# A change to a kernel

A Trainium2 kernel in raw Bass. Each change is traced through the code before it is run; then its result is given, and at the end why.

## The inputs

From the reference program:

~~~python
kernel_name = 'mk_gnn_preln_d4_gnn_r16_9c8155'
~~~

The reference program's inputs, by name, type and shape:

~~~text
x: float32 [3125, 64]
src: int32 [100000]
dst: int32 [100000]
edge_attr_64: float32 [100000, 64]
L0_gnn_W: float32 [8, 64, 64]
L0_gnn_a: float32 [8, 128, 1]
L0_gnn_merge_kernel: float32 [512, 64]
L1_gnn_w1_l: float32 [64, 64]
L1_gnn_b1: float32 [64]
L1_gnn_w1_r: float32 [64, 64]
L1_gnn_w2_l: float32 [64, 64]
L1_gnn_b2: float32 [64]
L1_gnn_w2_r: float32 [64, 64]
L2_gnn_W: float32 [64, 128]
L2_gnn_b: float32 [64]
L3_gnn_W_att: float32 [64, 512]
L3_gnn_att_src: float32 [8, 64]
L3_gnn_att_dst: float32 [8, 64]
L3_gnn_bias_att: float32 [64]
L3_gnn_W1: float32 [64, 128]
L3_gnn_b1: float32 [128]
L3_gnn_W2: float32 [128, 64]
L3_gnn_b2: float32 [64]
L3_gnn_ln1_g: float32 [64]
L3_gnn_ln1_b: float32 [64]
L3_gnn_ln2_g: float32 [64]
L3_gnn_ln2_b: float32 [64]
~~~

## The kernel

This version passes the check below. Parts that the changes do not touch are left out, as marked.

~~~python
import math
from contextlib import ExitStack
import concourse.bass as bass
from concourse import mybir
from concourse.bass import OrderedEngineSet
F32 = mybir.dt.float32
BF16 = mybir.dt.bfloat16
F16 = mybir.dt.float16
I32 = mybir.dt.int32
ALU = mybir.AluOpType
ACT = mybir.ActivationFunctionType
AX = mybir.AxisListType
N, E, F, H = 3125, 100000, 64, 8
P = 125
W = N // P
T = 4
U = 8
G = E // (P * T)
ROWS = 100
EACH = E // ROWS
HALVES = EACH // (P * T)
HF = H * F
D = 25
V = N // D
KV = G + V - 1
UV = 12
CW = 26 * D
FAR = 1.0e30
AT_ONCE = 2
HELD = 4
EARLY = 2
WIDE = 112
BATCH = 16
DEEP = 6
TILE = 128
TILES = (E + TILE - 1) // TILE
LAST = E - (TILES - 1) * TILE
TB = (TILES + TILE - 1) // TILE
RING = 12
PACK = 16
BLK = 128
J = 16
NW = W * BLK // J
STEPS3 = TILES + NW - 1
KJ = -(-STEPS3 // PACK) * PACK
STEPS = 4
GROUP = 4
AHEAD = 16
# ... lines 49 to 54 stand in the diff
PAIR = 2
IN_BANK = 4
ZS = 6
RAWS = 4
LOWEST = math.exp(-4.0)
PART = 64
NP = -(-TILES // PART)
RING3 = 320
R3 = F + 1 + H
E_PAD = TILES * TILE
STEPS2 = TILES + W - 1
KT = -(-STEPS2 // PACK) * PACK
class Own:
    def __init__(self, eng, sem):
        self.eng, self.sem, self.n = eng, sem, 0
    def __call__(self, instruction):
        self.n += 1
        instruction.then_inc(self.sem, 1)
        self.eng.wait_ge(self.sem, self.n)
def rounds(nc, eng, step, load, steps, u):
    last = steps // u - 1
    def one_round(q):
        if load:
            values = load(q)
            for j in range(u):
                step(q, j, values[j])
        else:
            for j in range(u):
                step(q, j)
    one_round(0)
    with nc.Fori(1, last, 1, engines=OrderedEngineSet([eng.engine]), hint_back_edge=True) as q:
        one_round(q)
    one_round(last)
def early(q, j, n):
    return isinstance(q, int) and q == 0 and j < n
def over(ap, shape):
    return ap.to_broadcast(list(shape))
class SharedSems:
    def __init__(self, nc, stack, n):
        self.nc, self.used = nc, 0
        self.all = [stack.enter_context(nc.semaphore(f"shared{i}")) for i in range(n)]
        assert [x.num for x in self.all] == list(range(self.all[0].num, self.all[0].num + n))
    def reset(self):
        if self.used:
            first = self.all[0].num
            self.nc.all_engine_barrier(sems_to_clear=range(first, first + self.used))
        self.used = 0
    def take(self):
        self.used += 1
        return self.all[self.used - 1]
class Scope:
    def __init__(self, nc, stack, tag, shared=None):
        self.nc, self.stack, self.tag, self.shared = nc, stack, tag, shared
        if shared:
            shared.reset()
    def sb(self, name, shape, dt=F32):
        return self.stack.enter_context(self.nc.sbuf_tensor(f"{self.tag}_{name}", shape, dt))
    def ps(self, name, shape=(128, 512)):
        return self.stack.enter_context(self.nc.psum_tensor(f"{self.tag}_{name}", list(shape), F32))
# ... lines 114 to 117 left out
    def pool_dma_sems(self, name, n):
        return [self.stack.enter_context(self.nc.semaphore(f"{self.tag}_{name}{i}")) for i in range(n)]
# ... lines 120 to 124 left out
class Unpack:
# ... lines 126 to 137 left out
    def place(self, k, window, ring):
        low, high = max(0, k - self.count + 1) // ring, min(k, TILES - 1) // ring
# ... lines 140 to 170 left out
def set_up(nc, m, io):
    with ExitStack() as stack:
# ... lines 173 to 193 left out
        def _(pool):
# ... lines 195 to 197 left out
            own(g.affine_select(out=m.ident[:, :], in_=m.ident[:, :], compare_op=ALU.not_equal, fill=1.0,
                                base=0, pattern=[[-1, 128]], channel_multiplier=1))
            own(g.memset(m.ones[:, :], 1.0))
            own(g.affine_select(out=m.upto[:, :], in_=m.ones[:, :], compare_op=ALU.is_ge, fill=0.0,
                                base=0, pattern=[[1, 128]], channel_multiplier=-1))
            own(g.iota(ints[:, :], pattern=[[1, P]], base=0, channel_multiplier=0))
            own(g.iota(step_ints[:, :], pattern=[[1, KT]], base=0, channel_multiplier=0))
            g.iota(group_ints[:, :], pattern=[[1, HALVES]], base=0, channel_multiplier=HALVES).then_inc(iota_made, 1)
# ... lines 206 to 475 left out
def attend(nc, m, tag):
    blocks = [(p, w0, n) for p in range(0, H, PAIR) for w0, n in BLOCKS]
    steps = [(b, w) for b in range(len(blocks)) for w in range(W)]
    with ExitStack() as stack:
# ... lines 480 to 498 left out
        heads_ready, inv_ready, shared, gathered, kept = (
            s.sem(n) for n in ("heads_ready", "inv_ready", "shared", "gathered", "kept"))
# ... lines 501 to 532 left out
        def _(pool):
# ... lines 534 to 538 left out
            def gather(b):
                p, w0, n = blocks[b]
                here = m.gathered[:, w0:w0 + n, :]
                pool.wait_ge(shared, b + 1)
                if p == 0:
                    g.tensor_tensor(here, share[:, 0, 0:n, :], share[:, 1, 0:n, :], ALU.add).then_inc(gathered, 1)
# ... lines 545 to 547 left out
                g.tensor_tensor(here, here, share[:, 1, 0:n, :], ALU.add).then_inc(gathered, 1)
# ... lines 549 to 559 left out
        def _(dve):
# ... lines 561 to 583 left out
            def divide(b):
# ... lines 585 to 591 left out
                if b:
                    dve.wait_ge(gathered, b)
# ... lines 594 to 792 left out
class Tiles:
# ... lines 794 to 806 left out
    def used(self, b):
        return min(TILE, TILES - TILE * b)
    def gpsimd(self, pool):
# ... lines 810 to 812 left out
        g.iota(self.index_i[:, :], pattern=[[TILE, TB]], base=0, channel_multiplier=1).then_inc(self.cleared, 1)
# ... lines 814 to 846 left out
            nc, o = self.nc, b % 4 * TILE
            nc.tensor.transpose(self.src_ps[:, b // 4, o:o + TILE], self.src_f[:, b, :], self.m.ident[:, :])
        for c in range(2):
            for b in range(TB):
                n = self.used(b)
                last = nc.tensor.matmul(self.ps[:, c, 0:KT // 2], self.m.ones[0:n, :],
                                        self.done[b][0:n, c * (KT // 2):(c + 1) * (KT // 2)],
                                        start=(b == 0), stop=(b == TB - 1))
        last.then_inc(self.from_pe, 1)
    def select(self, dve):
        v, m, own = self.nc.vector, self.m, self.own
        dve.wait_ge(self.from_pe, 1)
        own(v.tensor_copy(m.tile_src[:, 0:TB * TILE].rearrange("p (b t) -> p b t", t=TILE)[:, 0:4, :],
                          self.src_ps[:, 0, :].rearrange("p (b t) -> p b t", t=TILE)))
        own(v.tensor_copy(m.tile_src[:, 4 * TILE:TB * TILE], self.src_ps[:, 1, 0:(TB - 4) * TILE]))
        halves = self.tile_f[:, :].rearrange("p (c k) -> p c k", c=2)
        own(v.tensor_scalar(halves, self.ps[:, :, 0:KT // 2], float(TILES - 1), None, ALU.min))
        own(v.tensor_tensor(self.window_f[:, :], m.tile_iota[:, :], self.tile_f[:, :], ALU.subtract))
        for b in range(TB):
            own(v.tensor_scalar(self.done[b][:, :], self.tile_f[:, :], self.index[:, b:b + 1], None, ALU.is_equal))
        keep_windows(v, self.window_f, m.tile_words).then_inc(self.to_pe, 1)
    def pick_keys(self, pe):
        nc = self.nc
        pe.wait_ge(self.to_pe, 2)
        for c in range(2):
            for b in range(TB):
                n = self.used(b)
                last = nc.tensor.matmul(self.ps[:, c, 0:KT // 2], self.key[0:n, b, :],
                                        self.done[b][0:n, c * (KT // 2):(c + 1) * (KT // 2)],
                                        start=(b == 0), stop=(b == TB - 1))
        last.then_inc(self.from_pe, 1)
    def relate(self, dve):
        v = self.nc.vector
        dve.wait_ge(self.from_pe, 2)
        halves = (x.rearrange("p (c k) -> p c k", c=2) for x in (self.m.tile_rel[:, :], self.window_f[:, :]))
        rel, window = halves
        self.own(v.scalar_tensor_tensor(rel, window, -float(P), self.ps[:, :, 0:KT // 2], ALU.mult, ALU.add))
def tile_sum(nc, m, tag, edge_attr):
    rounds_n, batches = -(-STEPS2 // U), (TILES + U - 1) // U
    with ExitStack() as stack:
        s = Scope(nc, stack, tag, m.shared)
        rows = s.sb("rows", [TILE, RING, U, F])
        attr = s.sb("attr", [TILE, RING, U, F])
        hot = [s.sb(f"hot{i}", [TILE, U, P]) for i in range(4)]
        sum_ps = [s.ps(f"sum_ps{i}") for i in range(4)]
        hot_ready, msg_ready, sums_ready, acc_ready, zeroed = (
            s.sem(n) for n in ("hot_ready", "msg_ready", "sums_ready", "acc_ready", "zeroed"))
        attr_in = s.sems("attr_in", RING)
        rows_in = m.rows_in
        windows3 = Windows3(nc, s, m)
        block = stack.enter_context(nc.Block())
        def tiles_of(b):
            return min(U, TILES - U * b)
        def steps_of(r):
# ... lines 901 to 906 stand in the diff
                if b == RING:
                    windows3.load(sp)
                if b == 4 * RING:
                    windows3.fill(sp)
                if b >= RING:
                    sp.wait_ge(msg_ready, b - RING + 1)
                n = tiles_of(b)
                whole = n if b + 1 < batches else n - 1
                first = b * U * TILE
                sp.dma_start(attr[:, b % RING, 0:whole, :], edge_attr[first:first + whole * TILE, :].rearrange(
                    "(t e) f -> e t f", e=TILE)).then_inc(attr_in[b % RING], 16)
                if whole < n:
                    sp.dma_start(attr[0:LAST, b % RING, whole, :], edge_attr[E - LAST:E, :]).then_inc(attr_in[b % RING], 16)
        @block.gpsimd
        def _(pool):
            nc.gpsimd.memset(m.acc[:, :, 0:F], 0.0).then_inc(zeroed, 1)
            windows3.gpsimd(pool)
            for b in range(batches):
                if b >= RING:
# ... lines 926 to 931 stand in the diff
        @block.vector
        def _(dve):
            v, unpack = nc.vector, Unpack(nc, nc.vector, mybir.EngineType.DVE, m.tile_words, W)
            def one_hot(r):
                if r >= 4:
                    dve.wait_ge(sums_ready, r - 3)
                v.tensor_tensor(hot[r % 4][:, :, :], over(m.tile_rel[:, U * r:U * r + U].unsqueeze(2), (TILE, U, P)),
                                over(m.node_row[:, :].unsqueeze(1), (TILE, U, P)), ALU.is_equal).then_inc(hot_ready, 1)
            def messages(b):
                dve.wait_ge(rows_in[b % RING], m.rows_base[b % RING] + 16 * U * (b // RING) + 16 * tiles_of(b))
                dve.wait_ge(attr_in[b % RING], 16 * (b // RING + 1) + (16 if b + 1 == batches else 0))
                v.tensor_tensor(rows[:, b % RING, :, :], rows[:, b % RING, :, :], attr[:, b % RING, :, :],
                                ALU.mult).then_inc(msg_ready, 1)
            def accumulate(r):
                dve.wait_ge(sums_ready, r + 1)
                for k in steps_of(r):
                    window = unpack.window(k)
                    if k:
                        dve.wait_ge(acc_ready, k)
                    here, j = m.acc[:, bass.ds(window, 1), 0:F], k - U * r
                    v.tensor_tensor(here, here, sum_ps[r % 4][0:P, j * F:(j + 1) * F].unsqueeze(1),
                                    ALU.add).then_inc(acc_ready, 1)
            one_hot(0)
            messages(0)
            dve.wait_ge(zeroed, 1)
            for r in range(rounds_n):
                if r == 16:
                    windows3.find_finish(dve)
                if r == 20:
                    windows3.select(dve)
                if r == 24:
                    windows3.relate(dve)
                if r + 1 < rounds_n:
                    one_hot(r + 1)
                if r + 1 < batches:
                    messages(r + 1)
                accumulate(r)
        @block.tensor
        def _(pe):
            unpack = Unpack(nc, nc.tensor, mybir.EngineType.PE, m.tile_words, W)
            for r in range(rounds_n):
                if r == 17:
                    windows3.count_finished(pe)
                if r == 21:
                    windows3.pick_keys(pe)
                pe.wait_ge(hot_ready, r + 1)
                if r < batches:
                    pe.wait_ge(msg_ready, r + 1)
                if r >= 4:
                    pe.wait_ge(acc_ready, U * (r - 3))
                flat = rows[:, :, :, :].rearrange("p b t f -> p (b t) f")
                for k in steps_of(r):
                    j, place = k - U * r, unpack.place(k, unpack.window(k), U * RING)
# ... lines 985 to 988 left out
        for b in range(batches):
            m.rows_base[b % RING] += 16 * tiles_of(b)
# ... lines 991 to 1022 left out
def finish_layer0(nc, m):
    with ExitStack() as stack:
# ... lines 1025 to 1029 left out
        def _(dve):
            own, v = Own(dve, own_sem), nc.vector
            own(v.scalar_tensor_tensor(m.gathered[:, :, :], m.gathered[:, :, :], 0.2, m.gathered[:, :, :], ALU.mult, ALU.max))
            own(v.tensor_tensor(m.x[:, :, :], m.x[:, :, :], m.gathered[:, :, :], ALU.add))
# ... lines 1034 to 1097 left out
class Windows3:
# ... lines 1099 to 1121 left out
    def used(self, b):
        return min(TILE, TILES - TILE * b)
    def gpsimd(self, pool):
# ... lines 1125 to 1127 left out
        g.iota(self.index_i[:, :], pattern=[[TILE, TB]], base=0, channel_multiplier=1).then_inc(self.cleared, 1)
        g.iota(self.step_i[:, :], pattern=[[1, KJ]], base=0, channel_multiplier=0).then_inc(self.cleared, 1)
        g.iota(self.node_i[:, :], pattern=[[P, W]], base=0, channel_multiplier=1).then_inc(self.cleared, 1)
    def load(self, sp):
# ... lines 1132 to 1140 left out
        parts = PART * TILE * (NP - 1)
        left = TILES - PART * (NP - 1)
        sp.dma_start(m.first_tile[:, 0:NP - 1], m.dst[0:parts].rearrange("(q t e) -> t q e", t=PART, e=TILE)[:, :, 0],
# ... lines 1144 to 1146 left out
    def fill(self, sp):
        m = self.m
        sp.wait_ge(self.blanks, 1)
        sp.dma_start(m.firsts[0:E_PAD, :].rearrange("(p a c) h -> p a (c h)", p=TILE, c=46),
                     over(self.blank[:, :, :].rearrange("p c h -> p (c h)").unsqueeze(1), (TILE, TILES // 46, 46 * 2 * H))
# ... lines 1152 to 1160 left out
    def find_finish(self, dve):
# ... lines 1162 to 1181 left out
        for i in range(2):
            own(v.tensor_scalar(self.starts[:, 0, :, i], self.key[:, :, 0], m.ident[:, PART * i:PART * i + 1], None, ALU.mult))
            own(v.tensor_scalar(self.starts[:, 1, :, i], self.finish[:, :], m.ident[:, PART * i + PART - 1:PART * i + PART],
# ... lines 1185 to 1203 left out
    def select(self, dve):
# ... lines 1205 to 1207 left out
        own(v.tensor_scalar(halves, self.ps[:, :, 0:KJ // 2], float(TILES - 1), None, ALU.min))
# ... lines 1209 to 1221 left out
        before, inside = self.small[0:P, 64:64 + W], self.small[0:P, 128:128 + W]
# ... lines 1223 to 1322 left out
            for lo, hi in ((0, WIDE), (WIDE, P)):
                sp.dma_start(m.node_values[:, :].rearrange("(w p) c -> p w c", p=P)[lo:hi, :, :], m.values3[lo:hi, :, :]).then_inc(written, 16)
            sp.dma_start(m.node_loop[:, :].rearrange("(w p) h -> p w h", p=BLK), loop[:, :, :]).then_inc(written, 16)
            sp.wait_ge(copied, chunks)
            sp.dma_start(m.turned3[:, :], h_turned[:, :]).then_inc(written, 16)
            sp.wait_ge(written, 112)
        @block.gpsimd
        def _(pool):
            pool.wait_ge(values_ready, 1)
            for w in range(W):
                pool.indirect_dma_start(m.firsts[:, :], bass.IndirectOffsetOnAxis(ap=m.first_edge[:, w:w + 1], axis=0),
                                        m.values3[:, w, :], None).then_inc(m.scattered, 16)
def part_tiles(p):
    return min(PART, TILES - PART * p)
def attend3(nc, m):
    groups = -(-STEPS3 // STEPS)
    with ExitStack() as stack:
        s = Scope(nc, stack, "l3", m.shared)
        rows = s.sb("rows", [TILE, RING3, R3])
        att = s.sb("att", [TILE, RING3, H])
        hot = [s.sb(f"hot{i}", [TILE, STEPS, H, J]) for i in range(3)]
        step_att, here = s.sb("step_att", [TILE, AHEAD, STEPS, H]), s.sb("here", [TILE, HERE, J])
        factor = s.sb("factor", [TILE, KJ])
        key_i = [s.sb(f"key_i{i}", [PART, TILE], I32) for i in range(3)]
        key, same, gate = s.sb("key", [PART, TILE]), s.sb("same", [PART, TILE]), s.sb("gate", [PART, H * TILE + 1])
        of_values = m.values3[:, :, :].rearrange("p w c -> p (w c)")
        in_first, in_last = of_values[0:PART, 0:TILE], of_values[0:PART, TILE:2 * TILE]
        raw = s.sb("raw", [PART, TILE, 2 * H])
        z, top, spare = s.sb("z", [PART, H, TILE]), s.sb("top", [PART, H, TILE]), s.sb("spare", [TILE, H * TILE])
        near = spare[0:PART, :].rearrange("p (h e) -> p h e", h=H)
        loop_in, found = (spare[0:NW // 2, i * 2 * BLK:(i + 1) * 2 * BLK].rearrange("w (a j h) -> w a j h", a=2, h=H)
                          for i in range(2))
        loop_att = spare[0:NW // 2, 4 * BLK:6 * BLK].rearrange("w (a h j) -> w a h j", a=2, h=H)
        top_out = raw[:, 0:TILE // 2, :].rearrange("p e (a h) -> p (e a) h", a=2)
        pack = s.sb("pack", [PART, 4, H])
        first_last = s.sb("first_last", [PART, 2, H])
        last_keys, equal = s.sb("last_keys", [H, PART + 1]), s.sb("equal", [H, 2 * PART + 2])
        ends, ends_max = s.sb("ends", [H, 2 * PART + 1]), s.sb("ends_max", [H, 2 * PART + 1])
        change, shrink = s.sb("change", [H, 1]), s.sb("shrink", [H, 1])
        tile_first = s.sb("tile_first", [PART, NP, 2 * H])
        select = s.sb("select", [H, H, J])
        far_ps = s.ps("far_ps", (128, 2, 512))
        att_ps, small_ps = s.ps("att_ps"), s.ps("small_ps")
        sum_ps = [s.ps(f"sum_ps{i}") for i in range(4)]
        own_sem = s.sem("dve_step")
        first_in, firsts_in, found_in = s.pool_dma_sems("pool", 3)
        keys_in, keys_blank, raw_in, loops_in = s.sems("keys_in", 3), s.sem("keys_blank"), s.sem("raw_in"), s.sem("loops_in")
        keyed, top_begun, far_ready, packed = s.sem("keyed"), s.sem("top_begun"), s.sem("far_ready"), s.sem("packed")
        chained, change_ready, shrink_ready, ends_ready = (s.sem(n) for n in ("chained", "change_ready", "shrink_ready", "ends_ready"))
        back, top_ready, top_copied, top_written = (s.sem(n) for n in ("back", "top_ready", "top_copied", "top_written"))
        z_ready, exp_ready, att_turned, att_ready = (s.sem(n) for n in ("z_ready", "exp_ready", "att_turned", "att_ready"))
        hot_ready, sums_ready, acc_ready = (s.sem(n) for n in ("hot_ready", "sums_ready", "acc_ready"))
        here_ready, step_ready = s.sem("here_ready"), s.sem("step_ready")
        less_ready, loop_exp, loop_turned, select_ready = (s.sem(n) for n in ("less_ready", "loop_exp", "loop_turned", "select_ready"))
        rows_in, base = m.rows_in, list(m.rows_base)
# ... lines 1378 to 1383 stand in the diff
            return range(STEPS * g, min(STEPS * g + STEPS, STEPS3))
        def part_groups(p):
            return range(PART * p // STEPS, PART * (p + 1) // STEPS if p + 1 < NP else groups)
        @block.sync
        def _(sp):
            def load_keys(p):
                if p + 1 == NP:
                    sp.wait_ge(keys_blank, 1)
                elif p >= 2:
                    sp.wait_ge(keyed, p - 1)
                n, to = part_tiles(p), key_buffer(p)
                first = PART * TILE * p
                whole = n if p + 1 < NP else n - 1
                sp.dma_start(key_i[to][0:whole, :], m.dst[first:first + whole * TILE].rearrange("(t e) -> t e", e=TILE)
                             ).then_inc(keys_in[to], 16)
                if whole < n:
                    sp.dma_start(key_i[to][whole:n, 0:LAST], m.dst[E - LAST:E].rearrange("(t e) -> t e", t=1)
                                 ).then_inc(keys_in[to], 16)
            def load_raw(p):
                n, first = part_tiles(p), PART * TILE * p
                sp.dma_start(raw[0:n, :, :], m.firsts[first:first + n * TILE, :].rearrange("(t e) c -> t e c", e=TILE)
                             ).then_inc(raw_in, 16)
            load_keys(0)
            load_keys(1)
            sp.wait_ge(m.scattered, 16 * W)
            load_raw(0)
            for p in range(NP):
                if p + 2 < NP:
                    load_keys(p + 2)
                n, first = part_tiles(p), PART * TILE * p
                sp.wait_ge(top_copied, p + 1)
                sp.dma_start(m.reference[first:first + n * TILE, :].rearrange("(t e) h -> t e h", e=TILE), top_out[0:n]
                             ).then_inc(top_written, 16)
                sp.wait_ge(top_written, 16 * (p + 1))
                if p + 1 < NP:
                    load_raw(p + 1)
            sp.dma_start(spare[0:NW // 2, 0:2 * BLK].rearrange("w (a c) -> w a c", a=2),
                         m.node_loop.rearrange("(a w j) h -> w a (j h)", a=2, j=J)).then_inc(loops_in, 16)
        @block.gpsimd
        def _(pool):
            nc.gpsimd.memset(key_i[2][:, :], -1).then_inc(keys_blank, 1)
            def tile_firsts(p, landed):
                n = part_tiles(p)
                pool.indirect_dma_start(tile_first[0:n, p, :], None, m.node_values[:, :],
                                        bass.IndirectOffsetOnAxis(ap=m.first_tile[0:n, p:p + 1], axis=0)).then_inc(landed, 16)
            tile_firsts(0, first_in)
            for t in range(TILES):
                if t == PART:
                    for p in range(1, NP):
# ... lines 1433 to 1438 stand in the diff
            pool.wait_ge(top_written, 16 * NP)
            for c in range(2 * J):
                pool.indirect_dma_start(found[:, c // J, c % J, :], None, m.reference[:, :],
                                        bass.IndirectOffsetOnAxis(ap=m.found_index[:, c // J, c % J:c % J + 1], axis=0)
                                        ).then_inc(found_in, 16)
        @block.vector
        def _(dve):
            own, v = Own(dve, own_sem), nc.vector
            unpack = Unpack(nc, nc.vector, mybir.EngineType.DVE, m.words3, NW)
            def score(p):
                n = part_tiles(p)
                N_ = slice(0, n)
                dve.wait_ge(keys_in[key_buffer(p)], 16 * (p // 2 + 1) if p + 1 < NP else 32)
                v.tensor_copy(key[N_, :], key_i[key_buffer(p)][N_, :]).then_inc(keyed, 1)
                dve.wait_ge(keyed, p + 1)
                own(v.tensor_tensor(same[N_, 1:TILE], key[N_, 1:TILE], key[N_, 0:TILE - 1], ALU.is_equal))
                own(v.tensor_scalar(gate[N_, 0:H * TILE].rearrange("p (h e) -> p h e", h=H),
                                    over(same[N_, :].unsqueeze(1), (n, H, TILE)), -1.0, FAR, ALU.add, ALU.mult))
                dve.wait_ge(raw_in, 16 * (p + 1))
                if p == 0:
                    dve.wait_ge(first_in, 16)
                elif p == 1:
                    dve.wait_ge(firsts_in, 16 * (NP - 1))
                own(v.tensor_scalar(in_first[N_, :], key[N_, :], key[N_, 0:1], -FAR, ALU.not_equal, ALU.mult))
                own(v.tensor_scalar(in_last[N_, :], key[N_, :], key[N_, TILE - 1:TILE], -FAR, ALU.not_equal, ALU.mult))
                own(v.tensor_copy(raw[N_, 0, 0:H], tile_first[N_, p, 0:H]))
                for h in range(H):
                    last = v.tensor_tensor_scan(near[N_, h, :], same[N_, :], raw[N_, :, h], 0.0, ALU.mult, ALU.add)
                own(last)
                dve.wait_ge(far_ready, p + 1)
                far = far_ps[N_, :, :].rearrange("p c (h e) -> p (c h) e", e=TILE)
                own(v.tensor_tensor(z[N_, :, :], far, near[N_, :, :], ALU.add))
                own(v.scalar_tensor_tensor(z[N_, :, :], z[N_, :, :], 0.2, z[N_, :, :], ALU.mult, ALU.max))
                v.tensor_tensor(top[N_, :, :], z[N_, :, :], raw[N_, :, H:2 * H].rearrange("p e h -> p h e"),
                                ALU.max).then_inc(top_begun, 1)
                dve.wait_ge(top_begun, p + 1)
                flat_top, flat_near = top[N_, :, :].rearrange("p h e -> p (h e)"), spare[N_, :]
                own(v.tensor_tensor_scan(flat_near, gate[N_, 0:H * TILE], flat_top, -FAR, ALU.add, ALU.max))
                own(v.tensor_tensor_scan(flat_top[:, ::-1], gate[N_, 1:H * TILE + 1][:, ::-1], flat_near[:, ::-1], -FAR,
                                         ALU.add, ALU.max))
                v.tensor_copy(pack[N_, 0, :], top[N_, :, 0])
                v.tensor_copy(pack[N_, 1, :], top[N_, :, TILE - 1])
                v.tensor_copy(pack[N_, 2, :], over(key[N_, 0:1], (n, H)))
                v.tensor_copy(pack[N_, 3, :], over(key[N_, TILE - 1:TILE], (n, H))).then_inc(packed, 1)
            def join(p):
                n = part_tiles(p)
                dve.wait_ge(chained, p + 1)
                got = small_ps[0:H, 0:4 * PART].rearrange("p (a t) -> p a t", a=4)
                own(v.tensor_copy(last_keys[:, 1:n + 1], got[:, 3, 0:n]))
                v.tensor_tensor(equal[:, 1:2 * n:2], got[:, 2, 0:n], last_keys[:, 0:n], ALU.is_equal)
                v.tensor_tensor(equal[:, 2:2 * n + 1:2], got[:, 2, 0:n], last_keys[:, 1:n + 1], ALU.is_equal)
                v.tensor_copy(ends[:, 1:2 * n:2], got[:, 0, 0:n])
                own(v.tensor_copy(ends[:, 2:2 * n + 1:2], got[:, 1, 0:n]))
                own(v.tensor_scalar(equal[:, 1:2 * n + 1], equal[:, 1:2 * n + 1], -1.0, FAR, ALU.add, ALU.mult))
                own(v.memset(equal[:, 2 * n + 1:2 * n + 2], -FAR))
                own(v.tensor_tensor_scan(ends_max[:, 0:2 * n + 1], equal[:, 0:2 * n + 1], ends[:, 0:2 * n + 1], -FAR,
# ... lines 1495 to 1501 left out
            def settle(p):
                n = part_tiles(p)
                N_ = slice(0, n)
                dve.wait_ge(back, p + 1)
                own(v.tensor_copy(first_last[N_, :, :], small_ps[N_, 4 * PART:4 * PART + 2 * H].rearrange("p (a h) -> p a h", a=2)))
                own(v.tensor_copy(ends[:, 0:1], ends[:, 2 * n:2 * n + 1]))
                if p:
# ... lines 1509 to 1511 left out
                    own(v.scalar_tensor_tensor(factor[:, bass.ds(values[0], 1)], small_ps[:, 4 * PART + 2 * H:4 * PART + 2 * H + 1],
# ... lines 1513 to 1522 left out
            def build(g):
                if g >= 3:
                    dve.wait_ge(sums_ready, g - 2)
                o, n = STEPS * g % HERE, len(steps_of(g))
                if o == 0:
                    ahead = min(HERE, KJ - STEPS * g)
                    v.tensor_tensor(here[:, 0:ahead, :], over(m.rel3[:, STEPS * g:STEPS * g + ahead].unsqueeze(2), (TILE, ahead, J)),
                                    over(m.window_iota[:, :].unsqueeze(1), (TILE, ahead, J)), ALU.is_equal).then_inc(here_ready, 1)
                    dve.wait_ge(here_ready, STEPS * g // HERE + 1)
                dve.wait_ge(step_ready, g + 1)
                v.tensor_tensor(hot[g % 3][:, 0:n, :, :], over(here[:, o:o + n, :].unsqueeze(2), (TILE, n, H, J)),
                                over(step_att[:, g % AHEAD, 0:n, :].unsqueeze(3), (TILE, n, H, J)), ALU.mult).then_inc(hot_ready, 1)
            def accumulate(g):
                dve.wait_ge(sums_ready, g + 1)
                for k in steps_of(g):
                    i = k - STEPS * g
                    if k:
                        dve.wait_ge(acc_ready, k)
                    window = m.acc[:, bass.ds(unpack.window(k), 1), :].rearrange("p a f -> p (a f)")
                    v.scalar_tensor_tensor(window, window, factor[:, k:k + 1], sum_ps[g % 4][:, i * (F + 1):(i + 1) * (F + 1)],
                                           ALU.mult, ALU.add).then_inc(acc_ready, 1)
            own(v.memset(m.acc[:, :, :], 0.0))
            own(v.memset(factor[:, :], 1.0))
            own(v.memset(same[:, :], 0.0))
            own(v.memset(gate[:, H * TILE:H * TILE + 1], -FAR))
            own(v.memset(equal[:, 0:1], -FAR))
            own(v.memset(ends[:, 0:1], -FAR))
            own(v.memset(last_keys[:, 0:1], -1.0))
            v.tensor_copy(select[:, :, :], over(m.ident[0:H, 0:H].unsqueeze(2), (H, H, J))).then_inc(select_ready, 1)
            score(0)
            join(0)
            settle(0)
            for p in range(NP):
                for i, g in enumerate(part_groups(p)):
                    build(g)
                    if g >= 2:
                        accumulate(g - 2)
                    if p + 1 < NP and i == SCORED:
                        score(p + 1)
                    if p + 1 < NP and i == JOINED:
                        join(p + 1)
                    if p + 1 < NP and i == SETTLED:
                        settle(p + 1)
            for g in range(groups - 2, groups):
                accumulate(g)
            dve.wait_ge(loops_in, 16)
            dve.wait_ge(found_in, 16 * 2 * J)
            own(v.tensor_tensor(found[:, :, :, :], loop_in[:, :, :, :], found[:, :, :, :], ALU.subtract))
            v.tensor_scalar(found[:, :, :, :], found[:, :, :, :], 0.0, None, ALU.min).then_inc(less_ready, 1)
            dve.wait_ge(loop_turned, 1)
            own(v.tensor_copy(m.loop3[:, :], small_ps[:, 0:NW]))
        @block.tensor
        def _(pe):
            def turn_far(p):
                if p:
                    pe.wait_ge(z_ready, p)
                pe.wait_ge(*gathered(p))
                n, place = part_tiles(p), PART * p % RING3
                for h in range(H):
                    last = nc.tensor.transpose(far_ps[0:n, h // 4, h % 4 * TILE:(h % 4 + 1) * TILE],
                                               rows[:, place:place + n, F + 1 + h], m.ident[:, :])
                last.then_inc(far_ready, 1)
            def chain_ends(p):
                n = part_tiles(p)
                pe.wait_ge(packed, p + 1)
                for a in range(4):
                    last = nc.tensor.transpose(small_ps[0:H, a * PART:a * PART + n], pack[0:n, a, :], m.ident[0:n, 0:n])
                last.then_inc(chained, 1)
            def bring_back(p):
                n = part_tiles(p)
                pe.wait_ge(ends_ready, p + 1)
                for a in range(2):
                    nc.tensor.transpose(small_ps[0:n, 4 * PART + a * H:4 * PART + (a + 1) * H], ends[:, 1 + a:2 * n + a:2],
                                        m.ident[0:H, 0:H])
                pe.wait_ge(shrink_ready, p + 1)
                nc.tensor.matmul(small_ps[:, 4 * PART + 2 * H:4 * PART + 2 * H + 1], select[:, :, :].rearrange("p h j -> p (h j)"),
                                 shrink[:, :], start=True, stop=True).then_inc(back, 1)
            def turn_att(p):
                n = part_tiles(p)
                pe.wait_ge(exp_ready, p + 1)
                if p:
                    pe.wait_ge(att_ready, p)
                for h in range(H):
                    last = nc.tensor.transpose(att_ps[:, h * PART:h * PART + n], z[0:n, h, :], m.ident[0:n, 0:n])
                last.then_inc(att_turned, 1)
            def sums(g):
                pe.wait_ge(hot_ready, g + 1)
                if g >= 4:
                    pe.wait_ge(acc_ready, STEPS * (g - 3))
                for k in steps_of(g):
                    i, place = k - STEPS * g, unpack.place(k, unpack.window(k), RING3)
                    last = nc.tensor.matmul(sum_ps[g % 4][:, i * (F + 1):(i + 1) * (F + 1)],
                                            hot[g % 3][:, i, :, :].rearrange("p h j -> p (h j)"),
                                            rows[:, bass.ds(place, 1), 0:F + 1].rearrange("p a f -> p (a f)"),
                                            start=True, stop=True)
                last.then_inc(sums_ready, 1)
            unpack = Unpack(nc, nc.tensor, mybir.EngineType.PE, m.words3, NW)
            pe.wait_ge(select_ready, 1)
            turn_far(0)
            chain_ends(0)
            bring_back(0)
            turn_att(0)
            for p in range(NP):
                for i, g in enumerate(part_groups(p)):
                    sums(g)
                    if p + 1 < NP and i == SCORED:
                        turn_far(p + 1)
                        chain_ends(p + 1)
                    if p + 1 < NP and i == JOINED:
                        bring_back(p + 1)
                    if p + 1 < NP and i == SETTLED:
                        turn_att(p + 1)
            pe.wait_ge(loop_exp, 1)
            for a in range(2):
                last = nc.tensor.transpose(small_ps[:, a * (NW // 2):(a + 1) * (NW // 2)],
                                           loop_att[:, a, :, :].rearrange("w h j -> w (h j)"), m.ident[0:NW // 2, 0:NW // 2])
            last.then_inc(loop_turned, 1)
        @block.scalar
        def _(act):
            unpack = Unpack(nc, nc.scalar, mybir.EngineType.Activation, m.words3, NW)
            for p in range(NP):
                n = part_tiles(p)
                act.wait_ge(change_ready, p + 1)
                nc.scalar.activation(shrink[:, :], change[:, :], ACT.Exp).then_inc(shrink_ready, 1)
                act.wait_ge(z_ready, p + 1)
                nc.scalar.activation(z[0:n, :, :], z[0:n, :, :], ACT.Exp).then_inc(exp_ready, 1)
                nc.scalar.activation(top_out[0:n].rearrange("p e h -> p h e"), top[0:n, :, :], ACT.Copy).then_inc(top_copied, 1)
                act.wait_ge(att_turned, p + 1)
                place = PART * p % RING3
                nc.scalar.activation(att[:, place:place + n, :].rearrange("p t h -> p h t"),
                                     att_ps[:, :].rearrange("p (h t) -> p h t", h=H)[:, :, 0:n], ACT.Copy).then_inc(att_ready, 1)
                act.wait_ge(att_ready, p + 1)
                for g in part_groups(p):
                    if g >= AHEAD:
                        act.wait_ge(hot_ready, g - AHEAD + 1)
                    for k in steps_of(g):
                        place = unpack.place(k, unpack.window(k), RING3)
                        last = nc.scalar.activation(step_att[:, g % AHEAD, k - STEPS * g, :],
                                                    att[:, bass.ds(place, 1), :].rearrange("p a h -> p (a h)"), ACT.Copy)
                    last.then_inc(step_ready, 1)
            act.wait_ge(less_ready, 1)
            for a in range(2):
                last = nc.scalar.activation(loop_att[:, a, :, :], found[:, a, :, :].rearrange("w j h -> w h j"), ACT.Exp)
            last.then_inc(loop_exp, 1)
        for t in range(TILES):
            m.rows_base[t // PART % 4] += 16
def finish_layer3(nc, m, io, out):
    with ExitStack() as stack:
        s = Scope(nc, stack, "l3end", m.shared)
        norm_scratch(s)
        per = BLK // J
        cols = per * TILE
        groups = -(-W // GROUP)
        inv, less = s.sb("inv", [TILE, NW]), s.sb("less", [TILE, NW])
        less_turned = s.sb("less_turned", [NW // 2, 2, TILE])
        weights = [s.sb(f"weights{i}", [F, cols]) for i in range(WEIGHTS)]
        own_turned = s.sb("own_turned", [F, N + BLK - P])
        mine = [s.sb(f"mine{i}", [F, cols]) for i in range(2)]
        heads_in = [s.sb(f"heads_in{i}", [2 * F, H // 2, GROUP, BLK]) for i in range(2)]
        heads_sb = [s.sb(f"heads_sb{i}", [F, GROUP * BLK]) for i in range(2)]
        y = s.sb("y", [P, W, F])
        x1 = s.sb("x1", [P, W, F])
        x, h = s.sb("x", [P, W, F]), s.sb("h", [P, W, F])
        value, vectors = s.sb("value", [2 * F, H // 2, F]), s.sb("vectors", [P, 6 * F])
        ff1, ff1_b, ff2 = s.sb("ff1", [F, 2 * F]), s.sb("ff1_b", [2 * F, 1]), s.sb("ff2", [2 * F, F])
        hidden = s.sb("hidden", [2 * F, W * P])
        own_in, value_in, base_in, loaded = s.sem("own_in"), s.sem("value_in"), s.sem("base_in"), s.sem("loaded")
        ps_a = [s.ps(f"heads_t{i}", (128, 2, 512)) for i in range(2)]
        ps_h, ps_b = [s.ps(f"heads_ps{i}") for i in range(2)], [s.ps(f"back_ps{i}") for i in range(2)]
        dense1 = Dense(nc, s, m, ps_h, [ps_a[i // 2][:, i % 2, :] for i in range(4)], "ffn")
        own_sem, blank, turned = s.sem("dve_step"), s.sem("blank"), s.sem("heads_turned")
        less_ready, less_out, weights_out, weights_in = (
            s.sem("less_ready"), s.sem("less_out"), s.sem("weights_out"), s.sems("weights_in", WEIGHTS))
        less_copied, acc_ready, mine_ready, heads_ready = (
            s.sem(n) for n in ("less_copied", "acc_ready", "mine_ready", "heads_ready"))
        heads_done, heads_copied, heads_out, added = (
            s.sem(n) for n in ("heads_done", "heads_copied", "heads_out", "added"))
        ff_ready, ff_psum = s.sem("ff_ready"), s.sem("ff_psum")
        ff_out, result_ready, written = s.sem("ff_out"), s.sem("result_ready"), s.sem("written")
        block = stack.enter_context(nc.Block())
        bias_att, b2, g1, c1, g2, c2 = (vectors[:, i * F:(i + 1) * F] for i in range(6))
        chunks = (W + 3) // 4
        def rowwise(ap, n=W):
            return over(ap.unsqueeze(1), (P, n, F))
        def blocks_of(g):
            return range(GROUP * g, min(GROUP * g + GROUP, W))
        @block.vector
        def _(dve):
            own, v = Own(dve, own_sem), nc.vector
            def divide(w):
                o = w * per
                here = m.acc[:, o:o + per, 0:F]
                v.tensor_tensor(here, here, over(inv[:, o:o + per].unsqueeze(2), (TILE, per, F)), ALU.mult).then_inc(acc_ready, 1)
            def by_head(ap, half):
                return ap.rearrange("f (b h a j) -> f b h a j", h=H // 2, a=2, j=J)[:, :, :, half, :]
            def add_back(g):
                w0, n = GROUP * g, len(blocks_of(g))
                dve.wait_ge(heads_out, g + 1)
                v.tensor_tensor(y[:, w0:w0 + n, :], y[:, w0:w0 + n, :], ps_b[g % 2][0:P, 0:n * F].rearrange("p (w f) -> p w f", f=F),
                                ALU.add).then_inc(added, 1)
            own(v.tensor_tensor(inv[:, :], m.acc[:, :, F], m.loop3[:, :], ALU.add))
            own(v.tensor_scalar(inv[:, :], inv[:, :], 1e-16, None, ALU.add))
            own(v.reciprocal(inv[:, :], inv[:, :]))
# ... lines 1726 to 1881 left out
def program(nc, io, out):
    m = Memory()
    with ExitStack() as stack:
        def sb(name, shape, dt=F32):
            return stack.enter_context(nc.sbuf_tensor(name, shape, dt))
# ... lines 1887 to 1893 left out
        m.first_edge, m.first_tile = ints("first_edge", [P, W]), ints("first_tile", [PART, NP])
        m.found_index, m.values3 = ints("found_index", [NW // 2, 2, J]), sb("values3", [P, W, 2 * H])
        m.loop3 = sb("loop3", [TILE, NW])
        m.rows_in = [stack.enter_context(nc.semaphore(f"rows_in{i}")) for i in range(RING)]
        m.rows_base = [0] * RING
# ... lines 1899 to 1909 left out
        with ExitStack() as first:
            def first_sb(name, shape, dt=F32):
                return first.enter_context(nc.sbuf_tensor(name, shape, dt))
# ... lines 1913 to 1921 left out
            with ExitStack() as held:
                m.arena = held.enter_context(nc.sbuf_tensor("arena", [128, HELD * AT_ONCE * V // W * CW], F32))
                m.held = Counts(nc, held, m)
                with ExitStack() as layer0:
                    def layer0_sb(name, shape, dt=F32):
                        return layer0.enter_context(nc.sbuf_tensor(name, shape, dt))
# ... lines 1928 to 1931 left out
                    with ExitStack() as early:
                        def early_sb(name, shape, dt=F32):
                            return early.enter_context(nc.sbuf_tensor(name, shape, dt))
# ... lines 1935 to 1944 left out
                    m.gathered = layer0_sb("gathered", [P, W, F])
# ... lines 1946 to 1990 left out
~~~

## The check

Each version is built for the chip and then run in the instruction-level simulator with its race detector on. The run must end, and the outputs must be finite and agree with the reference within bounds. A version can fail by a data race, a semaphore race, a deadlock, NaN or inf, wrong values, a read of memory that it has not written, or a refusal by the build. The simulator fills memory that was never written with NaN and refuses most reads of bytes that still belong to an earlier tile.

## Change 1, to the kernel above

~~~diff
--- before.py
+++ after.py
@@ -49,6 +49,7 @@
 HERE = 16
 WEIGHTS = 4
 AT_LOAD = 4
+PACE = 4
 SCORED, JOINED, SETTLED = 4, 7, 10
 BLOCKS = [(0, 7), (7, 6), (13, 6), (19, 6)]
 WIDEST = 7
@@ -901,6 +902,9 @@
             return range(U * r, min(U * r + U, STEPS2))
         def finished(b):
             return b - RING + 4
+        def landed(k):
+            b = k // U
+            return rows_in[b % RING], m.rows_base[b % RING] + 16 * (U * (b // RING) + k % U + 1)
         @block.sync
         def _(sp):
             for b in range(batches):
@@ -926,6 +930,8 @@
                     pool.wait_ge(sums_ready, finished(b))
                 for t in range(tiles_of(b)):
                     k = U * b + t
+                    if k >= PACE and k % PACE == 0:
+                        pool.wait_ge(*landed(k - PACE))
                     pool.indirect_dma_start(rows[:, b % RING, t, :], None, m.hidden_rows[:, :],
                                             bass.IndirectOffsetOnAxis(ap=m.tile_src[:, k:k + 1], axis=0)
                                             ).then_inc(rows_in[b % RING], 16)
@@ -1378,6 +1384,9 @@
         block = stack.enter_context(nc.Block())
         def gathered(p):
             return rows_in[p % 4], base[p % 4] + 16 * (PART * (p // 4) + part_tiles(p))
+        def landed(t):
+            p = t // PART
+            return rows_in[p % 4], base[p % 4] + 16 * (PART * (p // 4) + t % PART + 1)
         def key_buffer(p):
             return p % 2 if p + 1 < NP else 2
         def steps_of(g):
@@ -1433,6 +1442,8 @@
                         tile_firsts(p, firsts_in)
                 if t >= RING3 and t % 8 == 0:
                     pool.wait_ge(sums_ready, (t + 7 - RING3 + NW - 1) // STEPS + 1)
+                if t >= PACE and t % PACE == 0:
+                    pool.wait_ge(*landed(t - PACE))
                 pool.indirect_dma_start(rows[:, t % RING3, :], None, m.table3[:, :],
                                         bass.IndirectOffsetOnAxis(ap=m.tile_src[:, t:t + 1], axis=0)
                                         ).then_inc(rows_in[t // PART % 4], 16)
~~~

### Trace

1. Hunks in order.
- `PACE = 4` is a new module constant.
- In `tile_sum`, `landed(k)` returns `rows_in[b % RING]` and a count.
- The `tile_sum` gpsimd loop gains a wait on `landed(k - PACE)` before every fourth gather into `rows`.
- In `attend3`, `landed(t)` returns `rows_in[p % 4]` and a count.
- The `attend3` gpsimd loop gains the same wait before every fourth gather.
No buffer, bank or shape changes.

2. Names. Does the new `landed` clash with `tile_firsts(p, landed)`? There the name is a parameter, so `.then_inc(landed, 1*16)` still receives `first_in` or `firsts_in`. The closures read `PACE`, `base`, `PART` and `part_tiles`, all defined. The waits add no operand and no space.

3. Counts in `tile_sum`. TILES = 782, U = 8, giving 98 batches; the last has 6 tiles.
- k=4: `landed(0)` is `rows_in[0]`, base+16.
- k=8: `landed(4)` is `rows_in[0]`, base+80.
- k=100: `landed(96)` has b=12, giving `rows_in[0]`, base+16*(8+0+1) = base+144. Batch 0 contributed 128 and tile 96 the next 16.
- k=780: `landed(776)` has b=97, giving `rows_in[1]`, base+16*(64+1). The eight earlier batches 1, 13, ..., 85 are full, so this is reachable.
`m.rows_base` is raised only after the block bodies, so the base is that of the entry.

4. Counts in `attend3`.
- t=4: base[0]+16.
- t=64: `landed(60)` gives base[0]+16*61.
- t=260: `landed(256)` has p=4, giving base[0]+16*65, after 64 gathers of part 0.
- t=780: `landed(776)` has p=12, giving base[0]+16*(192+9).
All are reachable.

5. Can the waits hang? Each one needs only gathers issued earlier on the same queue, and DMA engines do not wait on semaphores. At k=96 Pool first waits for `sums_ready` 4, which needs batches up to 3. Gather 92 was already issued, so no cycle forms. At t=320 the wait for 52 groups needs steps up to 207, whose rows were issued earlier. No deadlock follows.

6. Data hazards. Reuse of `rows` is still guarded by `pool.wait_ge(sums_ready, finished(b))` and the `RING3` wait. Consumers still wait for full batch counts in `messages` and `gathered(p)`. No reader relies on the new waits, so values cannot change.

7. Which increments can meet the new wait? At k=4 Pool has issued gathers 0, 1, 2 and 3, all with `.then_inc(rows_in[0], 16)` and nothing between them. The wait asks for base+16 and intends gather 0. Gathers 1 to 3 raise the same semaphore. The Trainium skill's DMA page says that 16 engines finish independently and each posts its own +1. It also says that a shared semaphore with two DMAs in flight can reach the first DMA's count before that DMA landed. Base+16 can therefore be made of parts of four gathers. Being on the same queue does not order completion.

8. Does a later trip close this? At k=8 the wait is base+80 with up to gathers 0 to 7 outstanding, again an intermediate value. At k=100 it is base+144 with 96 to 99 in flight. The `attend3` loop repeats the form from t=4. For these paced waits, only counts that cover everything outstanding on the semaphore would be unambiguous.

9. Do existing waits have this form? In `messages(b)` the count is the whole batch, and batch b+12 starts only after `sums_ready` b+4, which needs batch b consumed. That one is clean. In `attend3`, `gathered(0)` asks for base+1024 while part 4 (t=256 onward) also raises `rows_in[0]`, and no Pool wait orders t=256 behind that PE wait. On paper this is a similar overlap, so the check may tolerate same-queue increments, or may look only at transfers outstanding when the wait is met. The new waits differ in that the competing gathers are already issued at every wait. The overlap weakens the finding without removing it.

10. Weighing. Hang, bounds, data and values all close. The remaining fault is an intermediate-count wait on a semaphore shared by several DMAs in flight, first met at k=4 of `tile_sum`. The forecast is a semaphore race, with real doubt left by `gathered(0)`.

Verdict before the run: it fails with a semaphore race (chance of passing: 40 in 100).

### Result

The version failed with a semaphore race.

~~~text
SemaphoreRace: Pool (I-17172) waits for semaphore $100 rows_in0 >= 16, which can be met by Pool (I-17160) (incremented it to 16) and also by Pool (I-17169) (incremented it to 64): on hardware the wait may pass after either.
~~~

## Trying a fix

Step 7 found it: `landed(0)` asks `rows_in0` for 16, while Pool's four gathers up to k=3 raise it to 64, the message's second number. Each paced wait, also in `attend3`, must count every gather already issued on its semaphore, so both ask for the newest.

~~~diff
--- before.py
+++ after.py
@@ -932,5 +932,5 @@
                     k = U * b + t
                     if k >= PACE and k % PACE == 0:
-                        pool.wait_ge(*landed(k - PACE))
+                        pool.wait_ge(*landed(k - 1))
                     pool.indirect_dma_start(rows[:, b % RING, t, :], None, m.hidden_rows[:, :],
                                             bass.IndirectOffsetOnAxis(ap=m.tile_src[:, k:k + 1], axis=0)
@@ -1444,5 +1444,5 @@
                     pool.wait_ge(sums_ready, (t + 7 - RING3 + NW - 1) // STEPS + 1)
                 if t >= PACE and t % PACE == 0:
-                    pool.wait_ge(*landed(t - PACE))
+                    pool.wait_ge(*landed(t - 1))
                 pool.indirect_dma_start(rows[:, t % RING3, :], None, m.table3[:, :],
                                         bass.IndirectOffsetOnAxis(ap=m.tile_src[:, t:t + 1], axis=0)
~~~

At k=4 the wait asks for 64, all that gathers 0 to 3 can give; at k=8 it asks for 128. Later increments are issued behind the wait. `PACE` divides `U` and `PART`, so each group of four stays on one semaphore. Pacing remains, with at most four row gathers outstanding. Every count needs only issued gathers, so no cycle forms. The remaining risk is a base disturbed in left-out lines. Chance of passing: 92 in 100.

The patched version passed the check.

The pass confirms that a count covering every gather already issued on its semaphore cures the reported race, though the patched version was not run on a chip. It keeps the pacing and gives up an overlap: at each paced wait all earlier row gathers must have landed, where the change meant to let the newest three stay in flight. The `attend3` hunk was not tested alone. The run showed no fault in the base that the try's forecast doubted.

## Why change 1 failed

The deciding rule is that an increment which a wait does not count is safe when it is ordered after the wait, or after the increments that the wait counted. The gathers that the paced wait did not count, issued before it, were neither. Before the change Pool had no such wait: `messages` asked for whole batches, and slot reuse waited on `sums_ready`.

On a chip an early pass would only loosen the pacing. `messages` still waits for full batches, and slot reuse still waits on `sums_ready`, so for the reported wait only the checker objects (not run on a chip).

The trace in hindsight. The forecast was right, and step 7 decided it. The recounted totals hold (98 batches, base+144, base+1040 at k=780, 52 groups). Step 2 misquotes `.then_inc(landed, 1*16)`; the code has `.then_inc(landed, 16)`, with no effect.

Step 9's doubt that the check "may tolerate same-queue increments" is settled: both increments named are Pool's. Its `gathered(0)` overlap stands in the first passing kernel; why the check let it through is not shown. The patched version lacks it, since the wait at t=64 asks for base+1024, so t=256 is issued only after part 0 has landed. Step 5's claim about rows up to step 207 rests on the left-out body of `Unpack.place`.

To carry over. When a wait is added to pace DMAs that share a semaphore, list every DMA on that semaphore whose issue is not ordered after the wait. The count must cover each of them, except one whose increments are ordered after the increments that the wait counts; otherwise the value does not say which DMA landed.
